# A change to a kernel

A Trainium2 kernel in raw Bass. Each change is traced through the code before it is run; then its result is given, and at the end why.

## The inputs

From the reference program:

~~~python
kernel_name = 'mk_flamingo_gated_d2_seqx_r8_1b9f37'
~~~

The reference program's inputs, by name, type and shape:

~~~text
x: float32 [16, 128, 256]
ctx_1024: float32 [16, 128, 128]
mask_BxS2_bf1: bool [16, 128]
g_xattn: float32 [2]
g_ffn: float32 [2]
L0_xattn_Wq: float32 [256, 2048]
L0_xattn_Wk: float32 [128, 2048]
L0_xattn_Wv: float32 [128, 2048]
L0_xattn_Wo: float32 [2048, 256]
L0_xattn_gq: float32 [128]
L0_xattn_gk: float32 [128]
L0_ffn_gate_W_packed: int32 [2048, 128]
L0_ffn_gate_scales: float32 [2048, 8]
L0_ffn_up_W_packed: int32 [2048, 128]
L0_ffn_up_scales: float32 [2048, 8]
L0_ffn_down_W_packed: int32 [256, 1024]
L0_ffn_down_scales: float32 [256, 64]
L1_xattn_Wq: float32 [256, 2048]
L1_xattn_Wk: float32 [128, 1024]
L1_xattn_Wv: float32 [128, 1024]
L1_xattn_Wo: float32 [2048, 256]
L1_ffn_W_router: float32 [8, 256]
L1_ffn_W_sgate: float32 [1, 256]
L1_ffn_Ws_gate_up: float32 [256, 1408]
L1_ffn_Ws_down: float32 [704, 256]
L1_ffn_We_gate_up: float32 [8, 256, 352]
L1_ffn_We_down: float32 [8, 176, 256]
~~~

## The kernel

This version passes the check below. Parts that the changes do not touch are left out, as marked.

~~~python
from contextlib import ExitStack
import concourse.bass as bass
from concourse import mybir
F32 = mybir.dt.float32
F32R = mybir.dt.float32r
I32 = mybir.dt.int32
U8 = mybir.dt.uint8
F8 = mybir.dt.float8e3
ALU = mybir.AluOpType
ACT = mybir.ActivationFunctionType
AX = mybir.AxisListType
P = 128
B = 16
D = 256
KD = D // P
H = 16
GB = 4
G = B // GB
N = GB * P
QH = 4
NQ = H // QH
EPS = 1e-5
MASKED = -float(2 ** 100)
SKV = 8
I_SH, I_MOE, E = 704, 176, 8
# ... lines 26 to 28 left out
def f32(ap):
    return ap.bitcast(F32)
class Core:
    def __init__(self, nc, ctx):
        self.nc, self.ctx = nc, ctx
        self.x = self.sb("x_sb", [P, B, D])
        self.ident = self.sb("ident", [P, P])
        self.gates = self.sb("gates", [P, 4])
        self.half = self.sb("half", [P, 16])
        self.bn, self.mv, self.rstd = self.sb("bn", [P, GB, 6]), self.sb("mv", [P, 7, GB]), self.sb("rstd", [P, GB])
        self.bank = [ctx.enter_context(nc.psum_tensor(f"bank{i}", [P, N], F32)) for i in range(8)]
        self.sems = []
        self.x_loaded = self.sem("x_loaded_first"), self.sem("x_loaded_rest")
    def sem(self, name):
        self.sems.append(self.nc.alloc_semaphore(name))
        return self.sems[-1]
# ... lines 45 to 48 left out
    def sb(self, name, shape, dt=F32):
        return self.ctx.enter_context(self.nc.sbuf_tensor(name, shape, dt))
    def two_views(self, name, shape, ctx):
        offset = (self.nc.sbuf_base + 31) // 32 * 32
# ... lines 53 to 59 left out
    def __init__(self, nc, core, name, tiles=None):
        self.nc, self.core = nc, core
# ... lines 62 to 64 left out
    def statistics(self, dve, m):
        for b in range(GB):
            self.batch_statistics(m, b)
        self.moments(dve, m)
# ... lines 69 to 83 left out
    def root(self, pool, m):
        pool.wait_ge(self.moments_ready, m + 1)
        self.nc.gpsimd.tensor_tensor(self.rstd[:, :], self.mv[:, 1, :], self.core.half[:, 0:GB], ALU.pow).then_inc(self.rstd_ready, 1)
# ... lines 87 to 92 left out
        last = self.nc.vector.tensor_scalar(xn[:, b, :], flat(self.core.x[:, bass.ds(m * GB + b, 1), :]), self.mv[:, 0, b:b + 1],
                                            self.rstd[:, b:b + 1], ALU.subtract, ALU.mult)
# ... lines 95 to 98 left out
def flat(ap):
    return ap.rearrange("p a b -> p (a b)")
class EarlyWeights:
    def __init__(self, nc, core, offset, a):
# ... lines 103 to 105 left out
        self.ctx = at("ctx_early", [P, B, P], 2 * SKV * P + H * D)
        self.loaded = {n: core.sem(f"{n}_early_loaded") for n in "vkoc"}
        self.a = a
    def load(self, sp):
        a = self.a
        sp.dma_start(self.v[:, :], a["L1_xattn_Wv"]).then_inc(self.loaded["v"], 16)
# ... lines 112 to 152 stand in the diff
            return sum(is_product(k) == is_product(n) for k in range(n))
# ... lines 154 to 197 stand in the diff
                        pe.wait_ge(split_done if is_product(n - 8) else drained, before(n - 8) + 1)
                    if kind == "v_t":
                        pe.wait_ge(loaded_v, 16)
# ... lines 201 to 228 left out
                    last.then_inc(filled, 1)
# ... lines 230 to 232 left out
                return w["q"][part].rearrange("p k (h c) -> p h k c", c=P)[:, 2 * i:2 * i + 2, :, :]
            def bank_view(n, kind):
# ... lines 235 to 248 stand in the diff
                    elif kind == "q_t":
                        nc.scalar.activation(q_t[:, 2 * i:2 * i + 2, :, :].rearrange("p h k c -> p (h k c)"), core.bank[n % 8][:, :], ACT.Copy).then_inc(drained, 1)
                    elif kind == "ctx":
                        nc.scalar.activation(w["ctx_t"][:, i * N:(i + 1) * N], core.bank[n % 8][:, :], ACT.Copy).then_inc(drained, 1)
                    elif kind == "k_t":
# ... lines 254 to 285 stand in the diff
        Q0 C0 Rp1 T1 Q1 Kr2 S3 Qv0 Kr3 Sm2 Ch0 KN0 QT0 Cl0 Th1 Qv1 KH0 Qq0 W2 EX2 Sm3 QTc0 Tl1 Q2 R2 Qr0 EX3 C1
        Rp2 Qq1 QT1 Qv2 Q3 Ch1 R3 Qr1 T2 QTc1 Cl1 Qv3 Qq2 Qr2 KT0 Th2 KH1 Tl2 CT0 KTc0 W3 KH2 KT1 Rp3 QT2 C2 Qq3
        KH3 LNA0 KTc1 E0 QTc2 Ch2 E1 T3 KT2 Th3 KTc2 KT3 KTc3 Qp0 Qp1 Qp2 Cl2 QT3 Tl3 QTc3 LNB0 C3 Qr3 Ch3
        CT1 Cl3 Qp3 CN0 S4 Sm4"""
    only = {"LNA": 2, "LNB": 2, "X": 3, "CT": 2, "CN": NQ - 1, "E": NQ}
    order = []
    for word in text.split():
        name, i = word.rstrip("01234"), int(word[-1])
        if only.get(name, j) == j:
            order.append((name, i % GB, j + i // GB))
    return order
def second_order():
    early = {(0, 0): "LA0", (0, 1): "LA1", (0, 2): "PL0", (0, 3): "E0 E1", (1, 0): "NA0", (1, 1): "NA1", (1, 2): "LB0", (1, 3): "LB1", (2, 0): "LB2",
             (2, 1): "LB3", (2, 2): "X0 X1", (3, 1): "CM0"}
# ... lines 300 to 309 left out
    order = []
# ... lines 311 to 319 left out
        for word in words.split():
# ... lines 321 to 357 left out
    for word in final.split():
# ... lines 359 to 361 left out
        elif name in ("SH", "XF", "WB", "E"):
            order.append((G - 1, name, i, NQ))
        else:
            heads(name, i, G * NQ - 1)
    return order
# ... lines 367 to 394 stand in the diff
    with ExitStack() as ctx:
        def sb(name, shape, dt=F32):
            return ctx.enter_context(nc.sbuf_tensor(f"{name}_a{L}", shape, dt))
        def pair(name, shape):
            return [sb(f"{name}_{p}", shape, F32R) for p in ("hi", "lo")]
        sems = {}
        def sem(name):
            if name not in sems:
                sems[name] = core.sem(f"{name}_a{L}")
            return sems[name]
# ... lines 405 to 410 left out
        ctx_raw = sb("ctx_raw", [P, GB, P])
# ... lines 412 to 416 left out
        if L == 0:
            q_tok = sb("q_tok", [P, 2, QH * P])
            q_sq = sb("q_sq", [P, 2, QH * P])
            k_raw = sb("k_raw", [P, GB, QH * P])
# ... lines 421 to 426 stand in the diff
            q_r = sb("q_r", [P, 2, GB, QH])
        else:
# ... lines 429 to 432 left out
        root = float(P) ** -0.5
# ... lines 434 to 439 left out
        def round_of(name, g, j):
# ... lines 441 to 443 left out
                return g + 1
            if name in ROUTE:
# ... lines 446 to 464 stand in the diff
            released.update(router.released)
            released["XF"] = gate_up.released
        def walk(emit):
# ... lines 468 to 474 stand in the diff
                    emit("last", G - 1, *s)
            else:
                for g, *s in flat_order:
                    emit("flat", g, *s)
        def bank_of(part, g, name, i, j):
            fill = (DRAINED.get(name, name), i, j)
# ... lines 481 to 484 left out
        def _(sp):
            def load(g):
# ... lines 487 to 492 stand in the diff
                sp.wait_ge(sem("cn_ready"), g)
                load(g)
            sp.wait_ge(filled["Q"], 4 * G * NQ)
            if L == 0:
                packed.load(sp)
            else:
                gate_up.load(sp, a)
        @block.tensor
        def _(pe):
            def bank_free(part, g, step):
                if L == 1:
                    at = flat_ring.index((g, *step))
                    if at >= 2:
                        gb, n, i, j = flat_ring[at - 2]
                        pe.wait_ge(released[n], nth(per[n], round_of(n, gb, j), i))
                    return proj_bank[at % 2]
                ring, slots = rings[part]
# ... lines 510 to 516 stand in the diff
            def step(part, g, name, i, j):
                m = round_of(name, g, j)
# ... lines 519 to 526 left out
                if name == "X":
                    if i == 0:
# ... lines 529 to 536 stand in the diff
                elif name == "K":
# ... lines 538 to 548 stand in the diff
                        last = three_pass(nc, bank[:, :], [a[:, k, i * P:(i + 1) * P] for a in xt], [a[:, k, cols] for a in w["q"]],
                                          k == 0, k == KD - 1)
# ... lines 551 to 589 left out
                elif name == "W":
                    if i == 0:
# ... lines 592 to 597 stand in the diff
                                          hh == 0 and b % 2 == 0, hh == H - 1 and b % 2 == 1)
                    last.then_inc(sem("w_done"), 1)
# ... lines 600 to 613 left out
        def _(act):
            def step(part, g, name, i, j):
                m = round_of(name, g, j)
                fill = DRAINED.get(name, name)
# ... lines 618 to 620 left out
                elif name == "XF":
                    gate_up.tokens_hi(act, 0, i, bank)
# ... lines 623 to 635 stand in the diff
                    nc.scalar.activation(q_sq[:, i % 2, :], q_tok[:, i % 2, :], ACT.Square).then_inc(sem("q_squared"), 1)
                elif name == "QTc":
                    nc.scalar.activation(q[:, (j + 1) % 2, :, i * P:(i + 1) * P], bank[:, :].rearrange("p (h t) -> p h t", t=P),
                                         ACT.Copy).then_inc(sem("q_copied"), 1)
                elif name == "Qc":
                    nc.scalar.activation(q[:, (j + 1) % 2, i, :], bank[:, :], ACT.Copy).then_inc(sem("q_copied"), 1)
# ... lines 642 to 670 left out
        def _(dve):
            def step(part, g, name, i, j):
# ... lines 673 to 693 left out
                elif name == "LB":
                    norm.normalise_batch(dve, m, i, xn, sem("xn_ready"))
                elif name == "X":
                    dve.wait_ge(sem("x_hi_ready"), nth(2, m, i))
                    nc.vector.tensor_tensor(xt[1][:, i, :], bank[:, :], f32(xt[0][:, i, :]), ALU.subtract).then_inc(sem("x_split"), 1)
                elif name == "CT":
# ... lines 700 to 705 stand in the diff
                elif name == "Kc":
                    dve.wait_ge(filled["K"], nth(4, m, i))
                    nc.vector.tensor_copy(k_raw[:, i, :], bank[:, :]).then_inc(sem("k_copied"), 1)
                elif name == "Kr":
                    dve.wait_ge(sem("k_squared"), nth(4, m, i))
# ... lines 711 to 716 stand in the diff
                    dve.wait_ge(sem("q_squared"), nth(4, m, i))
                    nc.vector.tensor_reduce(q_ss[:, i, :], q_sq[:, i % 2, :].rearrange("p (h d) -> p h d", d=P), AX.X,
# ... lines 719 to 731 left out
                            last = nc.vector.tensor_tensor_reduce(scores[:, i % 2, h, :], s_bank[i % 2][:, h * P:(h + 1) * P], w["bias"][:, batch * P:(batch + 1) * P],
                                                                  1.0, -3.0e38, ALU.add, ALU.max, nmax[:, i % 2, h:h + 1])
# ... lines 734 to 752 left out
                elif name == "CM":
                    dve.wait_ge(sem("ctx_loaded"), m * 16 + 16)
                    mask = w["mask_col"][:, bass.ds(m * GB, GB)].unsqueeze(2).to_broadcast([P, GB, P])
                    nc.vector.tensor_tensor(cm[:, :, :], ctx_raw[:, :, :], mask, ALU.mult).then_inc(sem("ctx_masked"), 1)
                elif name == "CN":
                    dve.wait_ge(sem("cn_hi_ready"), m + 1)
                    src = ctx_raw if L == 0 else cm
                    nc.vector.tensor_tensor(flat(cn[1][:, :, :]), flat(src[:, :, :]), f32(flat(cn[0][:, :, :])),
# ... lines 761 to 766 stand in the diff
            for first in ["pc_ready", "out_read"] + (["k_summed"] if L == 0 else []):
                dve.sem_inc(sem(first), credit(first))
# ... lines 769 to 771 left out
        def _(pool):
            def step(part, g, name, i, j):
                m = round_of(name, g, j)
                if name in ROUTE:
                    router.gpsimd_step(pool, name, m, i, None)
                elif name == "LNF":
                    norm_after.root(pool, 0)
                elif name in ("LNA", "LM"):
                    norm.root(pool, m)
                elif name == "Rp":
                    pool.wait_ge(sem("rden_ready"), nth(4, m, i))
                    scale = rden[:, i % 2, :].unsqueeze(2).to_broadcast([P, QH, P])
                    nc.gpsimd.tensor_tensor(probs[:, i % 2, :, :], probs[:, i % 2, :, :], scale, ALU.mult).then_inc(sem("probs_scaled"), 1)
                elif name == "KN":
                    pool.wait_ge(sem("k_ss_ready"), m + 1)
                    nc.gpsimd.tensor_tensor(k_r[:, :], k_ss[:, :], core.half[:, :], ALU.pow).then_inc(sem("k_r_ready"), 1)
                    pool.wait_ge(sem("k_r_ready"), m + 1)
                elif name == "KH":
                    pool.wait_ge(sem("k_copied"), nth(4, m, i))
                    keys = k_raw[:, i, :].rearrange("p (h d) -> p h d", d=P)
                    scale = k_r[:, i * QH:(i + 1) * QH].unsqueeze(2).to_broadcast([P, QH, P])
                    nc.gpsimd.tensor_tensor(keys, keys, scale, ALU.mult).then_inc(sem("kh_ready"), 1)
# ... lines 794 to 799 stand in the diff
                "context_read": (sem("pc_ready"), 4 * G * NQ + credit("pc_ready")), "sums_read": (sem("out_read"), 2 * G + credit("out_read"))}
def flamingo(nc, a, out):
    with ExitStack() as whole:
        core = Core(nc, whole)
        early, packed = None, None
        shared_space = (nc.sbuf_base + 31) // 32 * 32
        for layer in range(2):
            gate_up = None
            norm, router = TokenNorm(nc, core, f"a{layer}"), None
            if layer == 0:
                norm_ffn = TokenNorm(nc, core, "f0")
            else:
                whole.enter_context(nc.sbuf_tensor("router_space", [P, ROUTER_SPACE // 4], F32))
                router = Router(nc, core, a, shared_space)
            home = (nc.sbuf_base + 31) // 32 * 32
            with ExitStack() as ctx:
                def pair(name, shape):
                    return [ctx.enter_context(nc.sbuf_tensor(f"{name}_{p}{layer}", shape, F32R)) for p in ("hi", "lo")]
                def sb(name, shape, dt=F32):
                    return ctx.enter_context(nc.sbuf_tensor(f"{name}{layer}", shape, dt))
                if layer == 0:
# ... lines 821 to 826 stand in the diff
                    w["q"], w["xt"] = pair("wq", [P, KD, H * P]), pair("xt_a", [P, KD, N])
                    w["ctx_t"] = sb("ctx_t", [P, B * P])
                    w["bias"] = sb("bias", [P, B * P])
# ... lines 830 to 837 stand in the diff
                else:
                    block = ctx.enter_context(nc.Block())
                    attended = attention(nc, core, block, layer, w, a, gate_up, norm, norm_ffn, packed, router)
                    routed_feed_forward(nc, core, block, a, out, gate_up, router, home, attended)
            if layer == 0:
                core.recycle_semaphores(norm_ffn.sems + [packed.loaded])
                early = EarlyWeights(nc, core, shared_space, a)
# ... lines 845 to 849 left out
    W = 3 * P
    def __init__(self, nc, core, a, offset):
        self.nc, self.a = nc, a
        def at(name, shape, dt=F32):
# ... lines 854 to 860 left out
        self.loaded = core.sem("packed_loaded")
# ... lines 862 to 876 left out
        self.nc, self.core, self.router = nc, core, router
        offset = (nc.sbuf_base + 31) // 32 * 32
# ... lines 879 to 888 left out
        self.loaded, self.ws_hi, self.ws_split = core.sem("gate_up_loaded"), core.sem("ws_hi"), core.sem("ws_split")
        self.filled, self.x_hi_ready, self.released = core.sem("x_filled_f1"), core.sem("x_hi_ready_f1"), core.sem("x_released_f1")
    def load(self, dma, a):
        shared = a["L1_ffn_Ws_gate_up"].rearrange("(k c) n -> c k n", c=P)
        for half in range(2):
# ... lines 894 to 899 left out
    def columns(self, i):
        return [slice(2 * FULL, 2 * I_SH)] if i == SLOTS - 1 else [slice(half * FULL + i * P, half * FULL + (i + 1) * P) for half in range(2)]
# ... lines 902 to 916 left out
        for cols in self.columns(i):
            self.nc.scalar.activation(self.ws[0][:, :, cols], self.ws_raw[:, :, cols], ACT.Copy).then_inc(self.ws_hi, 1)
    def weights_lo(self, dve, i):
        for half, cols in enumerate(self.columns(i)):
# ... lines 921 to 923 left out
def feed_forward(nc, core, early, norm, packed):
    NT = NF0 // P
    LAG = 2
    with ExitStack() as ctx:
        def sb(name, shape, dt=F32):
            return ctx.enter_context(nc.sbuf_tensor(f"{name}_f0", shape, dt))
        def pair(name, shape):
            return [sb(f"{name}_{p}", shape, F32R) for p in ("hi", "lo")]
        sems = {}
        def sem(name):
            if name not in sems:
                sems[name] = core.sem(f"{name}_f0")
            return sems[name]
# ... lines 937 to 973 left out
        orders = {"start": start, "body": group_order(True, True), "last": group_order(True, False)}
        per = {"X": 2, "DG": NT, "DD": NT}
        filled = {n: sem(f"{n.lower()}_filled") for n in per}
        released = {n: sem(f"{n.lower()}_released") for n in filled}
        rings = {}
        for part, order in orders.items():
# ... lines 980 to 998 left out
            def _(sp):
                sp.wait_ge(sem("value_ready"), 2 * NT)
                early.load(sp)
# ... lines 1002 to 1142 left out
            def _(pool):
                def step(part, g, name, i, groups):
                    m = g + groups
                    if name == "LNA":
                        norm.root(pool, m)
                    elif name == "VA":
                        if i == 0:
                            pool.wait_ge(sem("scaled"), 1)
                        if i >= 2:
                            pool.wait_ge(filled["DD"], i - 1)
                        scale = flat(packed.scale[:, i, :, :]).unsqueeze(2).to_broadcast([P, 24, 16])
                        for nib in range(2):
                            pool.wait_ge(sem("placed"), 2 * i + nib + 1)
                            quarter = codes[:, i % 2, nib, :].bitcast(F8).rearrange("p (b e n) -> p b e n", e=16, n=4)[:, :, :, 3]
                            nc.gpsimd.tensor_tensor(value[:, i % 2, :].rearrange("p (b e n) -> p b e n", e=16, n=2)[:, :, :, nib], quarter, scale,
                                                    ALU.mult).then_inc(sem("value_ready"), 1)
                step.engine = pool
                walk(step)
# ... lines 1161 to 1164 left out
DUP = 64
# ... lines 1166 to 1169 left out
ROUTER_SPACE = 33792
class Router:
    def __init__(self, nc, core, a, offset):
        self.nc, self.core, self.a, self.end = nc, core, a, offset
        def at(name, shape, dt=F32):
# ... lines 1175 to 1180 left out
        def sem(name):
            return core.sem(f"{name}_r")
        self.pay_space = offset
        self.pay = at("pay", [P, B, PAY])
        self.before, self.ones = at("before", [P, P], F32R), at("ones", [P, P], F32R)
# ... lines 1186 to 1196 left out
        self.base, self.lane, self.pad_row = at("base", [P, G + 1, E]), at("lane", [P, 1]), at("pad_row", [P, E], I32)
        self.spill, self.goal, self.number, self.dest = at("spill", [P, 40]), at("goal", [P, 40]), at("number", [P, 40]), at("dest", [P, 40], I32)
        self.norm = TokenNorm(nc, core, "f1", (at("bn", [P, GB, 6]), at("mv", [P, 7, GB]), at("rstd", [P, GB])))
        self.scratch = self.end
        self.tokens = at("tokens", [P, KD, N])
        self.raw = nc.alloc_sbuf_tensor_at("raw_r", [P, D], F32, offset=self.scratch)
        assert self.end <= offset + ROUTER_SPACE
        self.rows_in = nc.dram_tensor("rows_in", (E * REGION, PAY), F32, kind="Internal").ap()
        self.loaded, self.normed = sem("loaded"), sem("normed")
        self.filled = {n: sem(f"{n.lower()}_filled") for n in ("SR", "NX", "RT", "RK")}
        self.released = {n: sem(f"{n.lower()}_released") for n in ("SR", "NX", "RT", "RK")}
# ... lines 1208 to 1267 left out
        own = slice(m * GB, (m + 1) * GB)
# ... lines 1269 to 1276 left out
            nc.vector.tensor_copy(logit[:, :, :], bank[:, 0:64].rearrange("p (b r) -> p b r", r=16)[:, :, 0:NF]).then_inc(self.released["RT"], 1)
# ... lines 1278 to 1313 left out
            nc.vector.tensor_tensor(self.base[:, m + 1, :], self.base[:, m, :], bank[:, 64:64 + E], ALU.add).then_inc(self.released["RK"], 1)
# ... lines 1315 to 1327 left out
        nc, before, tri, base = self.nc, self.before, self.tri, self.base
# ... lines 1329 to 1351 left out
    def sem(name):
        if name not in sems:
            sems[name] = core.sem(f"{name}_f1")
        return sems[name]
    def at(name, offset, shape, dt=F32):
# ... lines 1357 to 1364 left out
    def behind(name, shape, dt=F32):
# ... lines 1366 to 1379 left out
    expert_f, first, local, expert_i, row_i = [at(n, router.scratch + 160 * k, [P, 40], t) for k, (n, t) in enumerate(
        (("expert_f", F32), ("first", F32), ("local", F32), ("expert_i", I32), ("row_i", I32)))]
    past, pad_rows = at("past", router.scratch + 800, [P, 40, E]), at("pad_rows", router.scratch + 2080, [P, PAY])
    number, spill, goal, dest, base = router.number, router.spill, router.goal, router.dest, router.base
# ... lines 1384 to 1439 left out
    order = steps("NA 3 0", "NA 3 1", "NA 3 2", "NA 3 3", "NM 3")
# ... lines 1441 to 1453 left out
    filled = {"X": gate_up.filled, "XT": sem("xt_filled"), **router.filled}
    released = {"X": gate_up.released, "XT": sem("xt_released"), **router.released}
    ring = [s for s in order if s[0] in filled]
# ... lines 1457 to 1464 left out
        fill = {"RL": ("RT", *step[1:]), "PL": ("RK", step[1])}.get(step[0], step)
        return bank_of(fill) if fill in ring else None
# ... lines 1467 to 1506 left out
        for half in range(2):
# ... lines 1508 to 1803 left out
    def _(pool):
        for step in order:
            name, arg = step[0], step[1:]
            if name in ROUTE:
                router.gpsimd_step(pool, *routing(step))
            elif name == "TB":
                pool.wait_ge(router.filled["RT"], G)
                nc.gpsimd.memset(pad_rows[:, :], 0.0).then_inc(sem("pads_made"), 1)
                pool.wait_ge(sem("pads_made"), 1)
                nc.gpsimd.memset(pad_rows[:, D:D + 1], float(2 ** 20)).then_inc(sem("pads_made"), 1)
                pool.wait_ge(sem("pads_made"), 2)
                pool.wait_ge(sem("pads_placed"), 1)
                for e in range(E):
                    router.scatter(pad_rows[:, :], router.pad_row[:, e:e + 1], router.rows_in[:, :], router.rows_sent)
            elif name == "DN":
                j, = arg
                pool.wait_ge(sem("dest_ready"), j + 1)
                pool.wait_ge(sem("y_ready"), j + 1)
                router.scatter(y_sb[:, j % 3, :], dest[:, j:j + 1], rows_out[:, :], sem(f"y_sent{j % 3}"))
# ... lines 1823 to 1843 left out
~~~

## The check

Each version is built for the chip and then run in the instruction-level simulator with its race detector on. The run must end, and the outputs must be finite and agree with the reference within bounds. A version can fail by a data race, a semaphore race, a deadlock, NaN or inf, wrong values, a read of memory that it has not written, or a refusal by the build. The simulator fills memory that was never written with NaN and refuses most reads of bytes that still belong to an earlier tile.

## Change 1, to the kernel above

~~~diff
--- before.py
+++ after.py
@@ -112,41 +112,27 @@
         sp.dma_start(self.k[:, :], a["L1_xattn_Wk"]).then_inc(self.loaded["k"], 16)
         sp.dma_start(self.ctx[:, :, :], a["ctx_1024"].rearrange("b s c -> s b c")).then_inc(self.loaded["c"], 16)
         sp.dma_start(self.o[:, :, :], a["L1_xattn_Wo"].rearrange("(h d) e -> d h e", d=P)).then_inc(self.loaded["o"], 16)
-def prepare_attention(nc, core, layer, Wq, Wk, Wv, Wo, w, a, early, norm):
-    kv = H if layer == 0 else SKV
-    rep = H // kv
-    nq_t = 0 if layer == 0 else KD * H // 4
-    nk_t = 0 if layer == 0 else kv // 4
-    nv_t = kv // 4
+def prepare_second(nc, core, Wq, w, a, early, norm):
+    kv, rep = SKV, H // SKV
+    nq_t, nk_t, nv_t = KD * H // 4, kv // 4, kv // 4
     with ExitStack() as ctx:
         def sb(name, shape, dt=F32):
-            return ctx.enter_context(nc.sbuf_tensor(f"{name}_p{layer}", shape, dt))
+            return ctx.enter_context(nc.sbuf_tensor(f"{name}_p1", shape, dt))
         def sem(name):
-            return core.sem(f"{name}_p{layer}")
+            return core.sem(f"{name}_p1")
         q_raw = sb("q_raw", [P, KD, H * P])
-        if early:
-            k_raw, v_raw, o_raw, ctx_raw = early.k, early.v, early.o, early.ctx
-        else:
-            k_raw, v_raw, o_raw = sb("k_raw", [P, kv * P]), sb("v_raw", [P, kv * P]), sb("o_raw", [P, H, D])
+        k_raw, v_raw, o_raw, ctx_raw = early.k, early.v, early.o, early.ctx
         v_t = sb("v_t", [P, kv, P])
         loaded_q = [sem(f"loaded_q{k}") for k in range(KD)]
-        loaded_k, loaded_v, loaded_o = (early.loaded[n] if early else sem(f"loaded_{n}") for n in "kvo")
-        filled, hi_done, raw_hi, drained, split_done = (sem(n) for n in ("bank_filled", "hi_done", "raw_hi_done", "transposes_drained", "split_done"))
-        if layer == 1:
-            q_t = sb("q_t", [P, H, KD, P])
-            k_t = sb("k_t", [P, kv, P])
-            maskrow, maskcol8 = sb("maskrow", [P, B * P], U8), sb("maskcol8", [P, B], U8)
-            loaded_c, loaded_m, zeroed = early.loaded["c"], sem("loaded_m"), sem("zeroed")
-        else:
-            small = sb("small", [P, 6])
-            loaded_s, zeroed, ident_made, made = (sem(n) for n in ("loaded_s", "zeroed", "ident_made", "made"))
+        loaded_k, loaded_v, loaded_o = (early.loaded[n] for n in "kvo")
+        filled, hi_done, drained, split_done = (sem(n) for n in ("bank_filled", "hi_done", "transposes_drained", "split_done"))
+        q_t = sb("q_t", [P, H, KD, P])
+        k_t = sb("k_t", [P, kv, P])
+        maskrow, maskcol8 = sb("maskrow", [P, B * P], U8), sb("maskcol8", [P, B], U8)
+        loaded_c, loaded_m = early.loaded["c"], sem("loaded_m")
         units = [("v_t", i) for i in range(nv_t)] + [("k_t", i) for i in range(nk_t)]
-        if layer == 1:
-            units += [("ctx", i) for i in range(G)]
-        units += [("vo", i) for i in range(H // 2)]
-        if layer == 1:
-            units += [("q_t", i) for i in range(nq_t)] + [("m", i) for i in range(KD * H // 4)]
-        as_loaded = [("vo", 3), ("vo", 6)]
+        units += [("ctx", i) for i in range(G)] + [("vo", i) for i in range(H // 2)]
+        units += [("q_t", i) for i in range(nq_t)] + [("m", i) for i in range(KD * H // 4)]
         def is_product(n):
             return units[n][0] in ("vo", "m")
         def before(n):
@@ -154,44 +140,16 @@
         with nc.Block() as block:
             @block.sync
             def _(sp):
-                if layer == 0:
-                    sp.dma_start(small[:, 0:2], a["g_xattn"].partition_broadcast(P)).then_inc(loaded_s, 16)
-                    sp.dma_start(small[:, 2:4], a["g_ffn"].partition_broadcast(P)).then_inc(loaded_s, 16)
-                    sp.dma_start(small[:, 4:5], a["L0_xattn_gq"].rearrange("(p a) -> p a", a=1)).then_inc(loaded_s, 16)
-                    sp.dma_start(small[:, 5:6], a["L0_xattn_gk"].rearrange("(p a) -> p a", a=1)).then_inc(loaded_s, 16)
-                    sp.dma_start(v_raw[:, :], Wv).then_inc(loaded_v, 16)
-                    sp.dma_start(o_raw[:, :, :], Wo.rearrange("(h d) e -> d h e", d=P)).then_inc(loaded_o, 16)
                 for k in range(KD):
                     sp.dma_start(q_raw[:, k, :], Wq[k * P:(k + 1) * P]).then_inc(loaded_q[k], 16)
-                if layer == 0:
-                    sp.dma_start(k_raw[:, :], Wk).then_inc(loaded_k, 16)
-                if layer == 0:
-                    for g in range(G):
-                        tokens = slice(g * GB, (g + 1) * GB)
-                        sp.dma_start(core.x[:, tokens, :], a["x"][tokens].rearrange("b s d -> s b d")).then_inc(core.x_loaded[g > 0], 16)
-                else:
-                    sp.dma_start(maskrow[:, :], a["mask_BxS2_bf1"].rearrange("b s -> (b s)").partition_broadcast(P)).then_inc(loaded_m, 16)
-                    with nc.allow_non_contiguous_dma("2 KB of mask, transposed"):
-                        sp.dma_start(maskcol8[:, :], a["mask_BxS2_bf1"].rearrange("b s -> s b")).then_inc(loaded_m, 16)
-            if layer == 0:
-                @block.gpsimd
-                def _(pool):
-                    nc.gpsimd.memset(core.ident[:, :], 0.0).then_inc(zeroed, 1)
-                    nc.gpsimd.memset(core.half[:, :], -0.5).then_inc(made, 1)
-                    pool.wait_ge(zeroed, 1)
-                    nc.gpsimd.affine_select(out=core.ident[:, :], in_=core.ident[:, :], compare_op=ALU.not_equal,
-                                            fill=1.0, base=0, pattern=[[-1, P]], channel_multiplier=1).then_inc(ident_made, 1)
-                    pool.wait_ge(made, 1)
-                    pool.wait_ge(raw_hi, 2)
-                    nc.gpsimd.tensor_tensor(w["q"][1][:, 1, :], q_raw[:, 1, :], f32(w["q"][0][:, 1, :]), ALU.subtract)
-            else:
-                @block.gpsimd
-                def _(pool):
-                    norm.root(pool, 0)
+                sp.dma_start(maskrow[:, :], a["mask_BxS2_bf1"].rearrange("b s -> (b s)").partition_broadcast(P)).then_inc(loaded_m, 16)
+                with nc.allow_non_contiguous_dma("2 KB of mask, transposed"):
+                    sp.dma_start(maskcol8[:, :], a["mask_BxS2_bf1"].rearrange("b s -> s b")).then_inc(loaded_m, 16)
+            @block.gpsimd
+            def _(pool):
+                norm.root(pool, 0)
             @block.tensor
             def _(pe):
-                if layer == 0:
-                    pe.wait_ge(ident_made, 1)
                 for n, (kind, i) in enumerate(units):
                     out = core.bank[n % 8]
                     if n >= 8:
@@ -235,14 +193,7 @@
                 return core.bank[n % 8][:, :].rearrange("p (h k c) -> p h k c", h=2, k=KD) if kind == "m" else core.bank[n % 8][:, :]
             @block.scalar
             def _(act):
-                if layer == 0:
-                    act.wait_ge(loaded_s, 64)
-                    nc.scalar.activation(core.gates[:, :], small[:, 0:4], ACT.Tanh)
                 for n, (kind, i) in enumerate(units):
-                    if layer == 0 and units[n] in as_loaded:
-                        k = as_loaded.index(units[n])
-                        act.wait_ge(loaded_q[k], 16)
-                        nc.scalar.activation(w["q"][0][:, k, :], q_raw[:, k, :], ACT.Copy).then_inc(raw_hi, 1)
                     act.wait_ge(filled, n + 1)
                     if kind == "v_t":
                         nc.scalar.activation(flat(v_t[:, 4 * i:4 * i + 4, :]), core.bank[n % 8][:, :], ACT.Copy).then_inc(drained, 1)
@@ -254,32 +205,18 @@
                         nc.scalar.activation(flat(k_t[:, 4 * i:4 * i + 4, :]), core.bank[n % 8][:, :], ACT.Copy).then_inc(drained, 1)
                     else:
                         nc.scalar.activation(target(kind, i, 0), bank_view(n, kind), ACT.Copy).then_inc(hi_done, 1)
-                if layer == 0:
-                    act.wait_ge(loaded_k, 16)
-                    nc.scalar.activation(w["k"][0][:, :], k_raw[:, :], ACT.Copy).then_inc(raw_hi, 1)
             @block.vector
             def _(dve):
-                if layer == 0:
-                    dve.wait_ge(loaded_s, 64)
-                    nc.vector.scalar_tensor_tensor(out=w["gain"][:, :], in0=small[:, 4:5], scalar=float(P) ** 0.5, in1=small[:, 5:6],
-                                                   op0=ALU.mult, op1=ALU.mult)
-                else:
-                    norm.statistics(dve, 0)
-                    dve.wait_ge(loaded_m, 32)
-                    nc.vector.tensor_scalar(w["bias"][:, :], maskrow[:, :], 1.0, -MASKED, ALU.subtract, ALU.mult)
-                    nc.vector.tensor_copy(w["mask_col"][:, :], maskcol8[:, :])
+                norm.statistics(dve, 0)
+                dve.wait_ge(loaded_m, 32)
+                nc.vector.tensor_scalar(w["bias"][:, :], maskrow[:, :], 1.0, -MASKED, ALU.subtract, ALU.mult)
+                nc.vector.tensor_copy(w["mask_col"][:, :], maskcol8[:, :])
                 for n, (kind, i) in enumerate(units):
                     if not is_product(n):
                         continue
-                    if layer == 0 and units[n] == as_loaded[0]:
-                        dve.wait_ge(raw_hi, 1)
-                        nc.vector.tensor_tensor(w["q"][1][:, 0, :], q_raw[:, 0, :], f32(w["q"][0][:, 0, :]), ALU.subtract)
                     dve.wait_ge(hi_done, before(n) + 1)
                     nc.vector.tensor_tensor(target(kind, i, 1), bank_view(n, kind), f32(target(kind, i, 0)),
                                             ALU.subtract).then_inc(split_done, 1)
-                if layer == 0:
-                    dve.wait_ge(raw_hi, KD + 1)
-                    nc.vector.tensor_tensor(w["k"][1][:, :], k_raw[:, :], f32(w["k"][0][:, :]), ALU.subtract)
 def quad_order(j):
     text = """
         K0 S1 Kc0 X0 EX0 Sm1 W0 R0 Kq0 K1 K2 W1 Rp0 K3 EX1 Kc1 Kq1 Kc2 Kr0 Kc3 X1 T0 R1 Th0 Kq2 S2 Kr1 Tl0 Kq3
@@ -367,28 +304,35 @@
 ROUTE = ("SR", "NA", "NM", "NB", "NX", "RT", "RL", "RS", "RQ", "RK", "PL", "SC")
 NEXT = ("LNA", "LNB", "LA", "LM", "LB", "X", "CT", "CM", "CN")
 PROJ = ("K", "Kc", "Kq", "Kr", "KN", "KH", "KT", "KTc", "Q", "Qc", "Qv", "Qq", "Qr", "Qp", "QT", "QTc")
-RING = ("X", "CT", "K", "Q", "KT", "QT", "SR", "NX", "RT", "RK", "XF")
+WEIGHTS = ("WK", "WQ", "VT", "VO")
+RING = ("X", "CT", "K", "Q", "KT", "QT", "SR", "NX", "RT", "RK", "XF", "VT", "VO")
 DRAINED = {"Kc": "K", "Qc": "Q", "Qv": "Q", "KTc": "KT", "QTc": "QT", "RL": "RT", "PL": "RK"}
 def orders_of():
     def each(j, *names):
         return [(name, i, j) for i in range(4) for name in names]
     pre = NQ - 1
-    start = [("LNA", 0, pre), ("LNB", 0, pre)]
-    start += [("CT", 0, pre), ("CT", 1, pre)] + [("K", 0, pre), ("Kc", 0, pre), ("K", 1, pre), ("Kc", 1, pre), ("Kq", 0, pre), ("Kr", 0, pre), ("K", 2, pre), ("Kc", 2, pre),
-                                                ("Kq", 1, pre), ("Kr", 1, pre), ("K", 3, pre), ("Kc", 3, pre)] + [(n, i, pre) for i in (2, 3) for n in ("Kq", "Kr")]
-    start += [("X", 0, pre), ("X", 1, pre)]
-    start += [("KN", 0, pre)] + each(pre, "KH") + [("Q", 0, pre), ("Qv", 0, pre)]
-    for i in range(4):
-        start += [("Q", i + 1, pre)] * (i < 3) + [("Qq", i, pre), ("QT", i, pre), ("QTc", i, pre), ("Qr", i, pre), ("Qp", i, pre)]
-        start += [("Qv", i + 1, pre)] * (i < 3)
-    start += each(pre, "KT", "KTc")
-    start += [("S", 0, NQ), ("Sm", 0, NQ), ("CN", 0, pre)]
-    start += [s for s in quad_order(NQ) if s[0] not in ("W", "E")]
+    def listed(text):
+        return [(word.rstrip("0123"), int(word[-1]), pre) for word in text.split()]
+    start = listed("""
+        WK0 CT0 CT1 LNA0 K0 Kc0 K1 Kc1 Kq0 LNB0 Kr0 K2 Kc2 Kq1 Kr1 K3 Kc3 Kq2 Kr2 Kq3 Kr3 WQ0 X0 X1 KN0 KH0 KH1 KH2 KH3 VT0 VT1
+        Q0 Qv0 Q1 Qq0 QT0 QTc0 Qr0 Qp0 Qv1 VT2 Q2 Qq1 QT1 QTc1 Qr1 Qp1 Qv2 VT3 Q3 Qq2 QT2 QTc2 Qr2 Qp2 Qv3 WK1 Qq3 QT3 QTc3 Qr3 Qp3
+        KT0 KTc0 KT1 KTc1 KT2 KTc2 KT3 KTc3""")
+    start += [("S", 0, NQ), ("Sm", 0, NQ), ("CN", 0, pre)] + listed("WQ1")
+    start += with_weights([s for s in quad_order(NQ) if s[0] not in ("W", "E")], {"Rp0": "VO0", "Rp1": "VO1", "Rp2": "WK2", "Rp3": "WQ2"})
     body = [s for j in range(1, NQ + 1) for s in quad_order(j)]
+    first = with_weights(quad_order(1), {"Rp0": "VO2", "Rp1": "VO3", "Rp2": "WK3", "Rp3": "WQ3"})
+    first += with_weights(quad_order(2), {"Rp0": "VO4", "Rp1": "VO5"}) + with_weights(quad_order(3), {"Rp0": "VO6", "Rp1": "VO7"}) + quad_order(NQ)
     last = [s for j in range(1, NQ) for s in quad_order(j)
             if s[0] not in NEXT and not (j == NQ - 1 and s[0] in PROJ) and s[2] < NQ]
     last += [("LNF", 0, NQ)] + each(NQ, "W") + [("E", 0, NQ), ("E", 1, NQ)]
-    return {"start": start, "body": body, "last": last}
+    return {"start": start, "first": first, "body": body, "last": last}
+def with_weights(order, behind):
+    out = []
+    for name, i, j in order:
+        out.append((name, i, j))
+        for word in behind.get(f"{name}{i}", "").split():
+            out.append((word[:-1], int(word[-1]), 0))
+    return out
 def attention(nc, core, block, layer, w, a, gate_up, norm, norm_after, packed, router):
     L = layer
     ctx_dram = a["ctx_1024"]
@@ -421,6 +365,7 @@
             k_sq = sb("k_sq", [P, 2, QH * P])
             kt = sb("kt", [P, GB, QH * P])
             ct = pair("ct", [P, GB, P])
+            small = sb("small", [P, 6])
             k_ss = sb("k_ss", [P, GB * QH])
             k_r = sb("k_r", [P, GB * QH])
             q_ss = sb("q_ss", [P, GB, QH])
@@ -446,19 +391,22 @@
                 return max(g - 1, 0)
             if name == "E":
                 return g
+            if name in WEIGHTS:
+                return 0
             return quads(g, j)
-        per = {"X": 2, "CT": 2, "K": 4, "Q": 4, "KT": 4, "QT": 4, "NX": 2, "SR": 1, "RT": 1, "RK": 1, "XF": 2}
-        filled = {n: sem(f"{n.lower()}_filled") for n in per if n not in ROUTE and n != "XF"}
+        per = {"X": 2, "CT": 2, "K": 4, "Q": 4, "KT": 4, "QT": 4, "NX": 2, "SR": 1, "RT": 1, "RK": 1, "XF": 2, "VT": 4, "VO": 8}
+        filled = {n: sem(f"{n.lower()}_filled") for n in per if n not in ROUTE and n != "XF" and (L == 0 or n not in WEIGHTS)}
         released = {"X": sem("x_split"), "CT": sem("ct_split"), "K": sem("k_copied"), "KT": sem("kt_copied"),
                     "Q": sem("q_tok_copied" if L == 0 else "q_copied"), "QT": sem("q_copied")}
         if L == 0:
+            released.update({"VT": sem("vt_copied"), "VO": sem("vo_split")})
             orders = orders_of()
             rings = {}
             for part, order in orders.items():
                 ring = [s for s in order if s[0] in RING]
                 shift = len(ring) % 2 if part == "start" else 0
                 rings[part] = ring, {s: (n + shift) % 2 for n, s in enumerate(ring)}
-            assert len(rings["body"][0]) % 2 == 0 and rings["start"][0][-2:] == rings["body"][0][-2:]
+            assert all(len(rings[part][0]) % 2 == 0 and rings[part][0][-2:] == rings["start"][0][-2:] for part in ("first", "body"))
         else:
             flat_order = second_order()
             flat_ring = [s for s in flat_order if s[1] in RING]
@@ -468,7 +416,9 @@
             if L == 0:
                 for s in orders["start"]:
                     emit("start", -1, *s)
-                with emit.engine.Fori(0, G - 1) as g:
+                for s in orders["first"]:
+                    emit("first", 0, *s)
+                with emit.engine.Fori(1, G - 1) as g:
                     for s in orders["body"]:
                         emit("body", g, *s)
                 for s in orders["last"]:
@@ -487,6 +437,32 @@
                 src = ctx_dram[bass.ds(g * GB, GB)].rearrange("b s c -> s b c")
                 sp.dma_start(ctx_raw[:, :, :], src).then_inc(sem("ctx_loaded"), 16)
             load(0)
+            if L == 0:
+                def columns(t):
+                    return slice(t * QH * P, (t + 1) * QH * P)
+                def tokens(m):
+                    own = slice(m * GB, (m + 1) * GB)
+                    sp.dma_start(core.x[:, own, :], a["x"][own].rearrange("b s d -> s b d")).then_inc(core.x_loaded[m > 0], 16)
+                def keys_of(t):
+                    sp.dma_start(w["k_raw"][:, columns(t)], a["L0_xattn_Wk"][:, columns(t)]).then_inc(sem("wk_loaded"), 16)
+                def queries_of(t):
+                    sp.dma_start(w["q_raw"][:, :, columns(t)], a["L0_xattn_Wq"].rearrange("(k p) n -> p k n", p=P)[:, :, columns(t)]).then_inc(sem("wq_loaded"), 16)
+                keys_of(0)
+                tokens(0)
+                queries_of(0)
+                sp.dma_start(small[:, 4:5], a["L0_xattn_gq"].rearrange("(p a) -> p a", a=1)).then_inc(sem("gains_loaded"), 16)
+                sp.dma_start(small[:, 5:6], a["L0_xattn_gk"].rearrange("(p a) -> p a", a=1)).then_inc(sem("gains_loaded"), 16)
+                sp.dma_start(w["v_raw"][:, :], a["L0_xattn_Wv"]).then_inc(sem("wv_loaded"), 16)
+                keys_of(1)
+                queries_of(1)
+                sp.dma_start(w["o_raw"][:, :, :], a["L0_xattn_Wo"].rearrange("(h d) e -> d h e", d=P)).then_inc(sem("wo_loaded"), 16)
+                for t in range(2, NQ):
+                    keys_of(t)
+                    queries_of(t)
+                for m in range(1, G):
+                    tokens(m)
+                sp.dma_start(small[:, 0:2], a["g_xattn"].partition_broadcast(P)).then_inc(sem("small_loaded"), 16)
+                sp.dma_start(small[:, 2:4], a["g_ffn"].partition_broadcast(P)).then_inc(sem("small_loaded"), 16)
             if L == 1:
                 router.load(sp)
             with sp.Fori(1, G) as g:
@@ -510,7 +486,12 @@
                 at = ring.index(step)
                 if at < 2 and part == "start":
                     return proj_bank[slots[step]]
-                before, gb = (ring, g) if at >= 2 else (rings["body"][0], g - 1)
+                if at >= 2:
+                    before, gb = ring, g
+                elif part == "first":
+                    before, gb = rings["start"][0], -1
+                else:
+                    before, gb = rings["body"][0], g - 1
                 n, i, j = before[at - 2]
                 pe.wait_ge(released[n], nth(per[n], round_of(n, gb, j), i))
                 return proj_bank[slots[step]]
@@ -529,8 +510,21 @@
                         pe.wait_ge(sem("xn_ready"), m + 1)
                     for b in range(GB):
                         last = nc.tensor.transpose(bank[:, b * P:(b + 1) * P], xn[:, b, i * P:(i + 1) * P], core.ident[:, :])
+                elif name == "VT":
+                    if i == 0:
+                        pe.wait_ge(sem("wv_loaded"), 16)
+                    for a_ in range(4):
+                        last = nc.tensor.transpose(bank[:, a_ * P:(a_ + 1) * P], w["v_raw"][:, (4 * i + a_) * P:(4 * i + a_ + 1) * P], core.ident[:, :])
+                elif name == "VO":
+                    if i == 0:
+                        pe.wait_ge(sem("wo_loaded"), 16)
+                        pe.wait_ge(sem("vt_copied"), 4)
+                    for h in (2 * i, 2 * i + 1):
+                        last = nc.tensor.matmul(bank[:, h % 2 * D:(h % 2 + 1) * D], w["v_t"][:, h, :], w["o_raw"][:, h, :], start=True, stop=True)
                 elif name == "CT":
                     if i == 0:
+                        if part == "start":
+                            pe.wait_ge(sem("ident_made"), 1)
                         pe.wait_ge(sem("ctx_loaded"), m * 16 + 16)
                     for a in range(2):
                         last = nc.tensor.transpose(bank[:, a * P:(a + 1) * P], ctx_raw[:, 2 * i + a, :], core.ident[:, :])
@@ -538,11 +532,15 @@
                     if i % 2 == 0:
                         pe.wait_ge(sem("ct_split"), nth(2, g + (j + 1) // NQ, i // 2))
                     t = (j + 1) % NQ
+                    if i == 0:
+                        pe.wait_ge(sem("wk_split"), t + 1)
                     cols = slice(t * QH * P, (t + 1) * QH * P)
                     last = three_pass(nc, bank[:, :], [c[:, i, :] for c in ct], [k[:, cols] for k in w["k"]], True, True)
                 elif name == "Q":
                     if i == 0:
                         pe.wait_ge(sem("x_split"), nth(2, g + (j + 1) // NQ, 1))
+                        if L == 0:
+                            pe.wait_ge(sem("wq_split"), (j + 1) % NQ + 1)
                     h = (j + 1) % NQ * QH + i
                     cols = slice((j + 1) % NQ * QH * P, ((j + 1) % NQ + 1) * QH * P)
                     for k in range(KD if L == 0 else 0):
@@ -592,6 +590,8 @@
                         pe.wait_ge(sem("pc_ready"), nth(4, m - 1, GB - 1) + credit("pc_ready"))
                     if i == 0 and j == 1:
                         pe.wait_ge(sem("out_read"), 2 * g + credit("out_read"))
+                    if L == 0 and i % 2 == 0:
+                        pe.wait_ge(sem("vo_split"), (j - 1) * 2 + i // 2 + 1)
                     hh = (j - 1) * QH + i
                     for b in range(GB):
                         last = three_pass(nc, out_of(b), [a[:, (j - 1) % 2, b, i, :] for a in pc], [a[:, hh, :] for a in w["vo"]],
@@ -623,13 +623,30 @@
                 elif name == "SH":
                     act.wait_ge(sem("s_filled"), 4 * G * NQ)
                     gate_up.weights_hi(act, i)
-                if name in ("X", "CT", "KTc", "Qc", "QTc"):
+                if name in ("X", "CT", "KTc", "Qc", "QTc", "VT", "VO"):
                     act.wait_ge(filled[fill], nth(per[fill], m, i))
                 if name == "X":
                     nc.scalar.activation(xt[0][:, i, :], bank[:, :], ACT.Copy).then_inc(sem("x_hi_ready"), 1)
                 elif name == "CT":
                     nc.scalar.activation(flat(ct[0][:, 2 * i:2 * i + 2, :]), bank[:, 0:2 * P], ACT.Copy).then_inc(sem("ct_hi_ready"), 1)
+                elif name == "WK":
+                    act.wait_ge(sem("wk_loaded"), 16 * i + 16)
+                    cols = slice(i * QH * P, (i + 1) * QH * P)
+                    nc.scalar.activation(w["k"][0][:, cols], w["k_raw"][:, cols], ACT.Copy).then_inc(sem("wk_hi"), 1)
+                elif name == "WQ":
+                    act.wait_ge(sem("wq_loaded"), 16 * i + 16)
+                    cols = slice(i * QH * P, (i + 1) * QH * P)
+                    nc.scalar.activation(w["q"][0][:, :, cols], w["q_raw"][:, :, cols], ACT.Copy).then_inc(sem("wq_hi"), 1)
+                elif name == "VT":
+                    nc.scalar.activation(flat(w["v_t"][:, 4 * i:4 * i + 4, :]), bank[:, :], ACT.Copy).then_inc(sem("vt_copied"), 1)
+                elif name == "VO":
+                    nc.scalar.activation(flat(w["vo"][0][:, 2 * i:2 * i + 2, :]), bank[:, :], ACT.Copy).then_inc(sem("vo_hi"), 1)
+                    if i == 7:
+                        act.wait_ge(sem("small_loaded"), 32)
+                        nc.scalar.activation(core.gates[:, :], small[:, 0:4], ACT.Tanh).then_inc(sem("gates_made"), 1)
                 elif name == "KTc":
+                    if part == "start" and i == 0:
+                        act.wait_ge(sem("gain_made"), 1)
                     nc.scalar.activation(kt[:, i, :], bank[:, :], ACT.Copy, scale=w["gain"][:, 0:1]).then_inc(sem("kt_copied"), 1)
                 elif name == "Qq":
                     act.wait_ge(sem("q_tok_copied"), nth(4, m, i))
@@ -700,6 +717,18 @@
                     dve.wait_ge(sem("ct_hi_ready"), nth(2, m, i))
                     hi, lo = (flat(c[:, 2 * i:2 * i + 2, :]) for c in ct)
                     nc.vector.tensor_tensor(lo, bank[:, 0:2 * P], f32(hi), ALU.subtract).then_inc(sem("ct_split"), 1)
+                elif name == "WK":
+                    dve.wait_ge(sem("wk_hi"), i + 1)
+                    cols = slice(i * QH * P, (i + 1) * QH * P)
+                    nc.vector.tensor_tensor(w["k"][1][:, cols], w["k_raw"][:, cols], f32(w["k"][0][:, cols]), ALU.subtract).then_inc(sem("wk_split"), 1)
+                elif name == "WQ":
+                    dve.wait_ge(sem("wq_hi"), i + 1)
+                    cols = slice(i * QH * P, (i + 1) * QH * P)
+                    nc.vector.tensor_tensor(w["q"][1][:, :, cols], w["q_raw"][:, :, cols], f32(w["q"][0][:, :, cols]), ALU.subtract).then_inc(sem("wq_split"), 1)
+                elif name == "VO":
+                    dve.wait_ge(sem("vo_hi"), i + 1)
+                    hi, lo = (flat(v[:, 2 * i:2 * i + 2, :]) for v in w["vo"])
+                    nc.vector.tensor_tensor(lo, bank[:, :], f32(hi), ALU.subtract).then_inc(sem("vo_split"), 1)
                 elif name == "Qv":
                     dve.wait_ge(filled["Q"], nth(4, m, i))
                     nc.vector.tensor_copy(q_tok[:, i % 2, :], bank[:, :]).then_inc(sem("q_tok_copied"), 1)
@@ -711,6 +740,10 @@
                     nc.vector.tensor_reduce(k_ss[:, i * QH:(i + 1) * QH], k_sq[:, i % 2, :].rearrange("p (h d) -> p h d", d=P), AX.X,
                                             ALU.add).then_inc(sem("k_summed"), 1)
                 elif name == "KN":
+                    if part == "start":
+                        dve.wait_ge(sem("gains_loaded"), 32)
+                        nc.vector.scalar_tensor_tensor(out=w["gain"][:, :], in0=small[:, 4:5], scalar=float(P) ** 0.5, in1=small[:, 5:6],
+                                                       op0=ALU.mult, op1=ALU.mult).then_inc(sem("gain_made"), 1)
                     dve.wait_ge(sem("k_summed"), nth(4, m, GB - 1) + credit("k_summed"))
                     nc.vector.tensor_scalar(k_ss[:, :], k_ss[:, :], P * EPS, None, ALU.add).then_inc(sem("k_ss_ready"), 1)
                 elif name == "Qr":
@@ -761,6 +794,8 @@
                                             ALU.subtract).then_inc(sem("cn_ready"), 1)
                 elif name == "E":
                     dve.wait_ge(sem("w_done"), g * H + (H if L == 0 or g < G - 1 else H - QH + 2 * i + 2))
+                    if L == 0:
+                        dve.wait_ge(sem("gates_made"), 1)
                     here = flat(core.x[:, bass.ds(g * GB + 2 * i, 2), :])
                     nc.vector.scalar_tensor_tensor(out=here, in0=out_bank[i][:, :], scalar=core.gates[:, L:L + 1], in1=here,
                                                    op0=ALU.mult, op1=ALU.add).then_inc(sem("out_read"), 1)
@@ -794,6 +829,14 @@
                 elif name == "Qp":
                     pool.wait_ge(sem("q_ss_ready"), nth(4, m, i))
                     nc.gpsimd.tensor_tensor(q_r[:, (j + 1) % 2, i, :], q_ss[:, i, :], core.half[:, 0:QH], ALU.pow).then_inc(sem("q_norm_ready"), 1)
+            if L == 0:
+                nc.gpsimd.memset(core.ident[:, :], 0.0).then_inc(sem("zeroed"), 1)
+                nc.gpsimd.memset(core.half[:, :], -0.5).then_inc(sem("half_made"), 1)
+                pool.wait_ge(sem("zeroed"), 1)
+                nc.gpsimd.affine_select(out=core.ident[:, :], in_=core.ident[:, :], compare_op=ALU.not_equal,
+                                        fill=1.0, base=0, pattern=[[-1, P]], channel_multiplier=1).then_inc(sem("ident_made"), 1)
+                pool.wait_ge(sem("half_made"), 1)
+                pool.wait_ge(sem("ident_made"), 1)
             step.engine = pool
             walk(step)
         return {"weights_used": (sem("w_done"), G * H - QH + GB), "scores_read": (sem("max_ready"), 4 * G * NQ), "probs_read": (sem("pt_ready"), 4 * G * NQ),
@@ -821,6 +864,10 @@
                     w = {"q": pair("wq", [P, KD, H * P]), "vo": pair("wvo", [P, H, D])}
                     w["k"] = pair("wk", [P, H * P])
                     w["gain"] = sb("gain", [P, 1])
+                    def raw(name, shape, kilobytes):
+                        return nc.alloc_sbuf_tensor_at(f"{name}_raw0", shape, F32, offset=home + 1024 * kilobytes)
+                    w["q_raw"], w["o_raw"], w["k_raw"] = raw("wq", [P, KD, H * P], 16), raw("wo", [P, H, D], 48), raw("wk", [P, H * P], 72)
+                    w["v_raw"], w["v_t"] = raw("wv", [P, H * P], 32), raw("wvt", [P, H, P], 40)
                 else:
                     w = {"vo": pair("wvo", [P, H, D])}
                     gate_up = SharedFront(nc, core, router)
@@ -830,8 +877,8 @@
                     w["mask_col"] = sb("mask_col", [P, B])
                 if layer == 0:
                     packed = PackedWeights(nc, core, a, shared_space)
-                prepare_attention(nc, core, layer, a[f"L{layer}_xattn_Wq"], a[f"L{layer}_xattn_Wk"], a[f"L{layer}_xattn_Wv"],
-                                  a[f"L{layer}_xattn_Wo"], w, a, early, norm)
+                if layer == 1:
+                    prepare_second(nc, core, a["L1_xattn_Wq"], w, a, early, norm)
                 if layer == 0:
                     with nc.Block() as block:
                         attention(nc, core, block, layer, w, a, gate_up, norm, norm_ffn, packed, router)
~~~

### Trace

1. Hunk by hunk.
 - `prepare_attention` becomes `prepare_second`, layer 1 only. The layer-0 loads, ident, half, gains, gates and the weight splits leave that block.
 - `orders_of` gains WK, WQ, VT, VO and a `first` part. `with_weights` inserts steps behind the Rp steps.
 - `attention` gains `small`, new `per`, `filled` and `released` entries, a ring assert, a `first` walk and `Fori(1, G - 1)`.
 - The sync queue gains loads on `wk_loaded`, `wq_loaded`, `wv_loaded`, `wo_loaded`, `gains_loaded`, `small_loaded` and `x_loaded`.
 - `bank_free` gets a `first` case. PE gains VT, VO and waits on `wk_split`, `wq_split`, `vo_split`, `ident_made`.
 - ACT, DVE and Pool gain the split steps, gates, gain and the ident/half prelude.
 - `flamingo` places five raw tensors at `home` plus 16, 48, 72, 32 and 40 KiB.

2. Layer-1 part: does `prepare_second` lose a wait? The `ident_made`, `loaded_s` and `raw_hi` waits go together with their layer-0 producers. `loaded_k, loaded_v, loaded_o` come from `early.loaded`, as the layer-1 branch had them. `kv=8` gives `nv_t=2`, `nk_t=2`, `nq_t=8`, unchanged. Closed.

3. Orders and rings: does the new assert hold? The last ring words of the quad text are KT3 and then QT3. In `start`, quad 4 ends with ("KT",3,4), ("QT",3,4), and `first` and `body` end with quad 4 too. The VO insertions sit behind Rp words, well before that tail. `first` is the body ring plus VO2 to VO7, six more fills, so its parity stays even. `shift` makes the start ring end on slot 1.
 For `first` at index 0, `before, gb = rings["start"][0], -1`. For body g=1, the previous tail is the body's with gb=0, which equals the tail of `first`. Both match the walk. VT and VO have round 0, and per 4 and 8 cover i=3 and i=7.

4. Do weights arrive before use in the walk? K in the pre part has j=3, t=0 and waits `wk_split` 1, with WK0 first. Quad 4 in `start` has t=1 and needs 2, with WK1 earlier. Quad 1 has t=2 and needs 3, with WK2 behind Rp2 of the start quad. Quad 2 has t=3 and needs 4, with WK3 in quad 1. Q follows the same pattern with WQ0, WQ1, WQ2, WQ3.
 W at j=1 needs `vo_split` 1 and 2 (VO0, VO1 in start). At j=2 it needs 3 and 4 (VO2, VO3 in quad 1). At j=3, VO4 and VO5 come in quad 2, and at j=4, VO6 and VO7 in quad 3. No wait cycle shows.

5. Do the raw placements destroy live data? From `home` the order is wq_hi 0..16, wq_lo 16..32, vo_hi 32..48, vo_lo 48..64, k_hi 64..72, k_lo 72..80 KiB. So q_raw is exactly wq_lo, o_raw is vo_lo, k_raw is k_lo, v_raw is the first half of vo_hi and v_t the second half. The lo writes are `raw - hi` in place, after `wk_hi`, `wq_hi` or `vo_hi`.
 VO i writes vo_hi at 32+2i KiB. For i=0..3 that is v_raw, dead because PE waited `vt_copied` 4. For i=4 it covers v_t heads 0..3; i=6 covers heads 8..11, read by VO4 and VO5; i=7 covers 12..15, read by VO6 and VO7. ACT waits `filled["VO"]` before each write. o_raw heads 2i and 2i+1 are overwritten only after VO i has read them. The overlay holds.

6. The new DMA waits. The sync queue issues, with no wait between them, `keys_of(0)`, then `keys_of(1)`, `keys_of(2)`, `keys_of(3)`, each `.then_inc(sem("wk_loaded"), 16)`. ACT waits `act.wait_ge(sem("wk_loaded"), 16 * i + 16)`: 16, 32, 48, 64. Can 16 be met by anything but `keys_of(0)`? Nothing makes `keys_of(1)` wait for WK0. The only instructions between them are other DMA issues, so both can be in flight.
 The Trainium skill's DMA page says completion is not FIFO per issuing engine, that a DMA's increment comes in parts from up to 16 engines, and that two in-flight DMAs on one semaphore let a wait pass before the earlier one has fully landed. Here fifteen increments of chunk 0 and one of chunk 1 meet 16. ACT then reads `w["k_raw"][:, cols]` of chunk 0 while one engine has yet to land.
 `wq_loaded` has the same form: four DMAs, waits at 16, 32, 48 and 64. Only the waits at 64 are sound.

7. Does any later line order those DMAs? `sp.wait_ge(sem("cn_ready"), g)` comes after all of them, and `load(0)` comes before with no wait. The replaced code had `loaded_q[k]`, one semaphore per chunk, so it offered no partial wait. The other new semaphores wait for their whole total: `gains_loaded` 32 of 32, `small_loaded` 32 of 32, `wv_loaded` and `wo_loaded` 16 of 16. So the suspicion of step 6 stands for `wk_loaded` and `wq_loaded`.

8. `x_loaded[m > 0]` carries three DMAs on its second semaphore, as before. The line that waits on it is left out.

9. Remaining places. CT0 waits `ident_made` on PE before any transpose. Pool waits `half_made` before its walk. `gain` is made at KN, and KTc waits `gain_made`. `core.gates` is made at VO7 and E waits `gates_made`; the first E is in quad 4 of `first`, behind VO7 in quad 3. VO puts two matmuls, each with start and stop, into separate column halves of one bank; nothing accumulates across them, so clearing the bank's bits is harmless. GpSimd touches no PSUM in the new lines. `small` adds 24 bytes per partition.

10. Weighing: order, ring and overlay all close. What remains is the partial wait on a semaphore shared by several DMAs in flight, met at the first ACT step, WK0, and again at WQ0. It shows first as a wait that different increments can meet; a data race on the raw chunk is the same fault's consequence. The forecast is a semaphore race on `wk_loaded`.

Verdict before the run: it fails with a semaphore race (chance of passing: 14 in 100).

### Result

The version failed with a semaphore race.

~~~text
SemaphoreRace: Activation (I-2794) waits for semaphore $128 wk_loaded_a0 >= 16, which can be met by SP (I-61) (incremented it to 16) and also by SP (I-67) (incremented it to 32): on hardware the wait may pass after either.
~~~

## Trying a fix

Step 6 found this fault: SP (I-61) is `keys_of(0)` and SP (I-67) is likely `keys_of(1)`, and either can meet Activation's wait for `wk_loaded_a0 >= 16` at WK0. Each chunk needs a count of its own, which leaves the loads unserialised; `wq_loaded` has the same slip.

~~~diff
--- before.py
+++ after.py
@@ -445,7 +445,7 @@
                     sp.dma_start(core.x[:, own, :], a["x"][own].rearrange("b s d -> s b d")).then_inc(core.x_loaded[m > 0], 16)
                 def keys_of(t):
-                    sp.dma_start(w["k_raw"][:, columns(t)], a["L0_xattn_Wk"][:, columns(t)]).then_inc(sem("wk_loaded"), 16)
+                    sp.dma_start(w["k_raw"][:, columns(t)], a["L0_xattn_Wk"][:, columns(t)]).then_inc(sem(f"wk_loaded{t}"), 16)
                 def queries_of(t):
-                    sp.dma_start(w["q_raw"][:, :, columns(t)], a["L0_xattn_Wq"].rearrange("(k p) n -> p k n", p=P)[:, :, columns(t)]).then_inc(sem("wq_loaded"), 16)
+                    sp.dma_start(w["q_raw"][:, :, columns(t)], a["L0_xattn_Wq"].rearrange("(k p) n -> p k n", p=P)[:, :, columns(t)]).then_inc(sem(f"wq_loaded{t}"), 16)
                 keys_of(0)
                 tokens(0)
@@ -631,9 +631,9 @@
                     nc.scalar.activation(flat(ct[0][:, 2 * i:2 * i + 2, :]), bank[:, 0:2 * P], ACT.Copy).then_inc(sem("ct_hi_ready"), 1)
                 elif name == "WK":
-                    act.wait_ge(sem("wk_loaded"), 16 * i + 16)
+                    act.wait_ge(sem(f"wk_loaded{i}"), 16)
                     cols = slice(i * QH * P, (i + 1) * QH * P)
                     nc.scalar.activation(w["k"][0][:, cols], w["k_raw"][:, cols], ACT.Copy).then_inc(sem("wk_hi"), 1)
                 elif name == "WQ":
-                    act.wait_ge(sem("wq_loaded"), 16 * i + 16)
+                    act.wait_ge(sem(f"wq_loaded{i}"), 16)
                     cols = slice(i * QH * P, (i + 1) * QH * P)
                     nc.scalar.activation(w["q"][0][:, :, cols], w["q_raw"][:, :, cols], ACT.Copy).then_inc(sem("wq_hi"), 1)
~~~

Each of the eight chunk semaphores now receives one DMA's 16, and ACT waits for exactly that 16 before it reads the same columns, so no other load can meet the wait. The patch adds six semaphores; the core has 256, of which some are reserved, and the message shows number 128 in use. The greater risk is a second fault behind the first, in the raw overlays or at a left-out line. The printed waits cover the overlays, so a pass is likelier. Chance of passing: 77 in 100.

The patched version deadlocked.

~~~text
DeadlockException: Deadlock detected!
simulate(): machine quiescent with 28 timeline(s) still parked — deadlock:
  core 0 I-18247: parked on SemWait { wait: SyncWait { sync_type: semaphore, id: 140, ant_name: Some("cn_ready_a0"), wait_mode: sem_ge_reg, wait_value: None, wait_reg: Some("SP_SP___fori_79_i_snap_82") }, receive_overhead_ns: 0 }
  core 0 I-266: parked on SemWait { wait: SyncWait { sync_type: semaphore, id: 121, ant_name: Some("k_copied_a0"), wait_mode: sem_ge_imm, wait_value: Some(6), wait_reg: None }, receive_overhead_ns: 12 }
  core 0 I-2865: parked on SemWait { wait: SyncWait { sync_type: semaphore, id: 118, ant_name: Some("vo_filled_a0"), wait_mode: sem_ge_imm, wait_value: Some(1), wait_reg: None }, receive_overhead_ns: 8 }
[cut]
~~~

### A second try, on top of the first

The first fault is gone: Activation has passed WK0 and now waits at VO0 for `vo_filled_a0` 1. A deadlock that the race hid now shows. `k_copied_a0` 6 is `nth(4, 1, 1)`, the release of K1 in the `start` quad, and I-266 is likely PE. `with_weights` puts VO0 behind Rp0, giving the ring K1, K2, VO0, K3. So `bank_free` for VO0 waits for Kc1, which stands later, behind EX1. Vector reaches VO0 first and waits for `vo_hi`, Activation waits for the fill, and the fill waits for Kc1. Step 4 missed this cycle. VO2, VO4 and VO6 repeat it in quads 1 to 3. A repair can place these fills after the release they need. Behind Kc3, both Kc2, which frees the bank of VO, and Kc3, which frees the next fill's, come earlier.

~~~diff
--- before.py
+++ after.py
@@ -319,8 +319,8 @@
         KT0 KTc0 KT1 KTc1 KT2 KTc2 KT3 KTc3""")
     start += [("S", 0, NQ), ("Sm", 0, NQ), ("CN", 0, pre)] + listed("WQ1")
-    start += with_weights([s for s in quad_order(NQ) if s[0] not in ("W", "E")], {"Rp0": "VO0", "Rp1": "VO1", "Rp2": "WK2", "Rp3": "WQ2"})
+    start += with_weights([s for s in quad_order(NQ) if s[0] not in ("W", "E")], {"Kc3": "VO0", "Rp1": "VO1", "Rp2": "WK2", "Rp3": "WQ2"})
     body = [s for j in range(1, NQ + 1) for s in quad_order(j)]
-    first = with_weights(quad_order(1), {"Rp0": "VO2", "Rp1": "VO3", "Rp2": "WK3", "Rp3": "WQ3"})
-    first += with_weights(quad_order(2), {"Rp0": "VO4", "Rp1": "VO5"}) + with_weights(quad_order(3), {"Rp0": "VO6", "Rp1": "VO7"}) + quad_order(NQ)
+    first = with_weights(quad_order(1), {"Kc3": "VO2", "Rp1": "VO3", "Rp2": "WK3", "Rp3": "WQ3"})
+    first += with_weights(quad_order(2), {"Kc3": "VO4", "Rp1": "VO5"}) + with_weights(quad_order(3), {"Kc3": "VO6", "Rp1": "VO7"}) + quad_order(NQ)
     last = [s for j in range(1, NQ) for s in quad_order(j)
             if s[0] not in NEXT and not (j == NQ - 1 and s[0] in PROJ) and s[2] < NQ]
~~~

Behind Kc3 the bank that each moved VO needs is already freed by Kc2. The VO fills behind Rp1 wait for the preceding VO, or for X1 in quad 3, and Q1 then waits only for Qv0, which Vector reaches without Q1. The ring counts and tails stay, and each `vo_split` count still comes a quad before its W steps. The remaining risk is a fault later in the walk that the deadlock hid, or a left-out wait. A pass is likelier. Chance of passing: 74 in 100.

The patched version passed the check.

The run passed with both patches in place, in the simulator and not on a chip. The deadlock run was already past the race at WK0, so it supports the first patch. No run tested the `wq_loaded` edits, or each moved VO step, alone. Together the patches cure both faults and add no wait. The cost is six more semaphores and the place of VO0, VO2, VO4 and VO6 behind Rp0; they still stand among the attention steps.

## Why change 1 failed

The race is decided by the Trainium skill's DMA page: completion is not FIFO per issuing engine, and two DMAs in flight on one semaphore can fill each other's count. Before the change Wq had `loaded_q[k]` per chunk and Wk was one DMA.

The deadlock has its own rule. A fill in a two-slot ring needs the fill two places before it released, and no engine may have to pass a step that waits for the new fill before it makes that release. Before the change the VO products ran in a block of their own, over eight banks, so no VO fill waited for a Kc step.

A chip could be harmed by the race too: the page reports partitions of a fresh chunk read stale on trn2. This kernel was not run on a chip.

The trace in hindsight. The forecast of the first failure was right, and step 6 decided it. Another fault lay behind it, which the trace missed.

Step 4 says "No wait cycle shows". It checked that each weight step comes before its use, but not that a VO fill's bank is free by then. The second run contradicts it. Step 3 checked the parity and the tail of the rings, which say nothing of the steps between a fill and the release it needs. Step 10's statement that the order closes falls with step 4.

Step 3 also misstates the quad text: its last ring word is CT1, after QT3. The conclusion holds, because `only` keeps CT for quad 2 alone, so quad 4 does end its ring on KT3 and QT3.

Step 5 has one false phrase: "The lo writes are `raw - hi` in place, after `wk_hi`, `wq_hi` or `vo_hi`". For VO the first operand is `bank[:, :]`, not a raw tensor; the order argument there survives, since PE has already read those `o_raw` heads.

No run reported `wq_loaded`; its doubt follows by the same rule as that of `wk_loaded`. Step 8 rested on a left-out line; the patched version passed with it unchanged, but the printed code does not show its wait.

To carry over. When one load is split into several DMAs issued without waits between them, check that each wait asks for the semaphore's whole outstanding count, or that each chunk has its own semaphore; a running threshold on a shared one does not identify the chunk. When a fill is inserted into a bank ring, check also that the release it needs can be reached on every engine without passing a step that waits for that fill.
